# A change to a kernel

A Trainium2 kernel in raw Bass. Each change is traced through the code before it is run; then its result is given, and at the end why.

## The inputs

From the reference program:

~~~python
kernel_name = 'mk_xattn_seq_d2_seqx_r4_78b9ad'
~~~

The reference program's inputs, by name, type and shape:

~~~text
x: float32 [16, 128, 512]
ctx_2048: float32 [16, 128, 512]
L0_xattn_ln1_w: float32 [512]
L0_xattn_ln1_b: float32 [512]
L0_xattn_ln2_w: float32 [512]
L0_xattn_ln2_b: float32 [512]
L0_xattn_maa_x: float32 [512]
L0_xattn_maa_w1: float32 [512, 160]
L0_xattn_maa_w2: float32 [5, 32, 512]
L0_xattn_maa_stack: float32 [5, 512]
L0_xattn_time_decay: float32 [512]
L0_xattn_decay_w1: float32 [512, 64]
L0_xattn_decay_w2: float32 [64, 512]
L0_xattn_faaaa: float32 [32, 16]
L0_xattn_Wr: float32 [512, 512]
L0_xattn_Wk: float32 [512, 512]
L0_xattn_Wv: float32 [512, 512]
L0_xattn_Wg: float32 [512, 512]
L0_xattn_Wo: float32 [512, 512]
L0_xattn_gn_w: float32 [512]
L0_xattn_gn_b: float32 [512]
L0_xattn_ffn_maa_k: float32 [512]
L0_xattn_ffn_maa_r: float32 [512]
L0_xattn_ffn_Wk: float32 [512, 512]
L0_xattn_ffn_Wr: float32 [512, 512]
L0_xattn_ffn_Wv: float32 [512, 512]
L1_xattn_ln1_scale: float32 [512]
L1_xattn_ln1_offset: float32 [512]
L1_xattn_wq1: float32 [512, 2048]
L1_xattn_bq1: float32 [2048]
L1_xattn_wk1: float32 [512, 2048]
L1_xattn_bk1: float32 [2048]
L1_xattn_wv1: float32 [512, 2048]
L1_xattn_bv1: float32 [2048]
L1_xattn_wo1: float32 [2048, 512]
L1_xattn_bo1: float32 [512]
L1_xattn_bias_k1: float32 [1, 1, 16, 128]
L1_xattn_bias_v1: float32 [1, 1, 16, 128]
L1_xattn_ln2_scale: float32 [512]
L1_xattn_ln2_offset: float32 [512]
L1_xattn_wq2: float32 [512, 2048]
L1_xattn_bq2: float32 [2048]
L1_xattn_wk2: float32 [512, 2048]
L1_xattn_bk2: float32 [2048]
L1_xattn_wv2: float32 [512, 2048]
L1_xattn_bv2: float32 [2048]
L1_xattn_wo2: float32 [2048, 512]
L1_xattn_bo2: float32 [512]
L1_xattn_bias_k2: float32 [1, 1, 16, 128]
L1_xattn_bias_v2: float32 [1, 1, 16, 128]
L1_xattn_ln_mlp_scale: float32 [512]
L1_xattn_ln_mlp_offset: float32 [512]
L1_xattn_w_fc1: float32 [512, 2048]
L1_xattn_b_fc1: float32 [2048]
L1_xattn_w_fc2: float32 [2048, 512]
L1_xattn_b_fc2: float32 [512]
~~~

## The kernel

This version passes the check below. Parts that the changes do not touch are left out, as marked.

~~~python
import math
from contextlib import ExitStack
import numpy as np
import concourse.bass as bass
from concourse import mybir
ALU = mybir.AluOpType
ACT = mybir.ActivationFunctionType
AX = mybir.AxisListType.X
F32 = mybir.dt.float32
FR = mybir.dt.float32r
P = 128
B, L, E = 16, 128, 512
EC = E // P
NQ = B // 4
QT = 4 * L
# ... lines 16 to 24 left out
VEC = {n: i * EC for i, n in enumerate(VEC_NAMES)}
# ... lines 26 to 33 left out
def mm3(pe, out, lhs, rhs, first, last):
    pe.matmul(out, lhs[0], rhs[0], start=first, stop=False)
    pe.matmul(out, lhs[0], rhs[1], start=False, stop=False)
    return pe.matmul(out, lhs[1], rhs[0], start=False, stop=last)
# ... lines 38 to 45 left out
def layernorm_dve(v, x4, xn4, stats, mv, std, rstd, bn_done, stats_ready, std_ready, xn0_ready, n, link):
# ... lines 47 to 49 left out
    for b in range(4):
        v.tensor_scalar(xn4[:, b, :], x4[:, b, :], mv[:, b, 0:1], rstd[:, b:b + 1], ALU.subtract,
                        ALU.mult).then_inc(xn0_ready, 1)
def time_mix(nc, io, x2, common):
    MIX = [None, 1, 2, 0, 3, 4]
    STEPS = 32
    with ExitStack() as ctx:
# ... lines 57 to 67 left out
        vec, ident, eps, xq, xres, raw = [common[n] for n in ("vec", "ident", "eps", "xq", "xres", "raw")]
# ... lines 69 to 82 left out
        lora2p = sb("lora2p", [96, 5, E], FR)
# ... lines 84 to 100 left out
        h5 = sb("h5", [P, QT])
# ... lines 102 to 104 left out
        rr, packed = shared("rr", [P, EC, QT], "packed", [96, 4, QT])
        kk, h5_split = shared("kk", [P, EC, 4, L + 1], "h5_split", [P, 4, QT])
# ... lines 107 to 112 left out
        first_in, const_in = sem("first_in"), sem("const_in")
        wv_in, wkr_in, spread_in, late_in = sem("wv_in"), sem("wkr_in"), sem("spread_in"), sem("late_in")
        w_hi_ready, w_ready = sem("w_hi_ready"), sem("w_ready")
# ... lines 116 to 122 left out
        lora_full, lora_out, hl_hi, hl_lo = sem("lora_full"), sem("lora_out"), sem("hl_hi"), sem("hl_lo")
        pack_in = [sem("pack_in%d" % s) for s in range(3)]
# ... lines 125 to 134 left out
        y_ready, wo_full = sem("y_ready"), sem("wo_full")
        def flat(tile):
            return tile[:, :, :, :].rearrange("p a b c -> p (a b c)")[:, 0:4 * QT].rearrange("p (a b) -> p a b", a=4)
        def place(j, c):
            return (j - 1) * 4 + c if j < 3 else 16 + c if j == 4 else 8 + 2 * c + (j == 5)
        def quad3(ap):
            return ap.rearrange("p (b t) -> p b t", b=4)
        state = [flat(xn)[:, 0:2, :], flat(xn)[:, 2:4, :]]
        prod = [xf[:, 0:2, :], xf[:, 2:4, :], sx[:, 0:2, :], sx[:, 2:4, :]]
        h4 = ew[0:LORA, :]
        xnT = [vb[:, c, :] for c in range(EC)]
        gn = [pj[0], pj[0], pj[0], mx[1]]
        head_sum = grs
        raw_lora2 = wd[:].rearrange("p c b t -> p c (b t)")[0:96, :, :]
        raw_lora2_last = flat(vv)[0:96, 2:3, :]
        FIRST = (("vec", vec), ("ident", ident), ("prev1", prev), ("lora1", lora1), ("dec1", dec1))
        N_FIRST = 16 * len(FIRST)
        CONSTS = (("head_sum", head_sum), ("centre", centre), ("head_mean4", head_mean4), ("unpack", unpack), ("pick_k", pick_k), ("spread_v", spread_v),
                  ("dec2", dec2))
        N_CONST = 16 * len(CONSTS)
        block = ctx.enter_context(nc.Block())
        @block.sync
        def _(sp):
            def load_x(q, b):
                sp.dma_start(xq[:, b, :], io["x"][bass.ds(q * 4 + b, 1)].rearrange("a t e -> (a t) e")).then_inc(x_in[b // 3], 16)
            for b in range(4):
                load_x(0, b)
            for name, tile in FIRST:
                sp.dma_start(tile[:], io[name]).then_inc(first_in, 16)
            sp.dma_start(wv[:], io["l0w"][0]).then_inc(wv_in, 16)
            sp.dma_start(raw_lora2, io["lora2r"][:, 0:4, :]).then_inc(spread_in, 16)
            sp.dma_start(raw_lora2_last, io["lora2r"][:, 4:5, :]).then_inc(spread_in, 16)
            for name, tile in CONSTS:
                sp.dma_start(tile[:], io[name]).then_inc(const_in, 16)
            def store(q):
                sp.wait_ge(res_added, q * 4 + 4)
                sp.dma_start(x2[bass.ds(q * 4, 4)].rearrange("b t e -> t b e"), xres[:]).then_inc(x2_out, 16)
            def load_rows(q):
                sp.wait_ge(xn0_ready, q * 4)
                for b in range(4):
                    load_x(q, b)
            def load_states(q):
                if q > 0:
# ... lines 178 to 186 stand in the diff
                sp.wait_ge(x2_out, q * 16 + 16)
                sp.dma_start(xres[:], io["x"][bass.ds(q * 4, 4)].rearrange("b t e -> t b e")).then_inc(res_in, 16)
                if q < NQ - 2:
                    load_rows(q + 2)
                if q < NQ - 1:
                    load_states(q + 1)
                    store(q)
            sp.wait_ge(xn0_ready, NQ * 4)
            sp.dma_start(xq[:], x2[0:4].rearrange("b t e -> t b e")).then_inc(x_in[0], 16)
            sp.dma_start(common["prev0"][:], io["prev0"]).then_inc(cm_first_in, 16)
            for w, (full, count) in enumerate(((v_full, NQ * 4), (k_full, NQ * 4), (r_full, NQ * 4))):
                sp.wait_ge(full, count)
                sp.dma_start((wv, wk, wr)[w], io["l0w"][5 + w]).then_inc(cm_first_in, 16)
            store(NQ - 1)
        @block.gpsimd
        def _(gp):
            gp.memset(eps[:], EPS).then_inc(ready, 1)
            gp.memset(rest[:], 0.0).then_inc(x2_out, 16)
            def pack(s, m):
                hi, lo = (h5_split[32 * m:32 * m + 32, 0, :], h5_split[32 * m:32 * m + 32, 1, :]) if m < 4 else (
                    h5_split[0:LORA, 2, :], h5_split[0:LORA, 3, :])
                for k, part in enumerate((hi, hi, lo)):
                    gp.dma_start(packed[32 * k:32 * k + 32, s % 4, :], part).then_inc(pack_in[min(s, 2)], 16)
            def receptance_key(q, f):
# ... lines 211 to 218 left out
                gp.tensor_tensor(quad3(h5[:]), quad3(rr[:, f, :]), kk[:, f, :, 1:L + 1], ALU.mult).then_inc(rk_ready, 1)
            def value_lo(q, c):
                gp.wait_ge(v_hi_ready, q * 3 + c)
                gp.tensor_tensor(quad3(v_lo[:, c % 2, :]), vv[:, c, :, 0:L], quad3(v_hi[:, c % 2, :]), ALU.subtract).then_inc(v_split_ready, 1)
            def bonus(q, f):
                gp.wait_ge(bonus_out, q * 4 + (f + 1))
                if f < 2 and q > 0:
                    gp.wait_ge(cent_full, q * 4)
                gp.tensor_tensor(quad3(bb[:, f % 2, :]), quad3(ew[:]), vv[:, f, :, 1:L + 1], ALU.mult).then_inc(bonus_used, 1)
            def gate_mix(q, c):
                gp.wait_ge(xg_mixed, q * 4 + (c + 1))
                gp.tensor_tensor(xg[:, c, :], xg[:, c, :], sx[:, c, :], ALU.mult).then_inc(xg_ready, 1)
                gp.wait_ge(xg_ready, q * 8 + (2 * c + 1))
                gp.tensor_tensor(quad3(xg[:, c, :]), quad3(xg[:, c, :]), xn[:, c, :, 1:L + 1], ALU.add).then_inc(xg_ready, 1)
            def add_bonus(q, f):
                gp.wait_ge(att_ready, q * 4 + (f + 1))
                gp.wait_ge(bonus_used, q * 8 + (f * 2 + 2 if f < 3 else 6))
                gp.tensor_tensor(h5[:], h5[:], bb[:, f % 2, :], ALU.add).then_inc(bonus_used, 1)
            gp.wait_ge(w_ready, 1)
            gp.memset(wd[:], 0.0).then_inc(ready, 1)
# ... lines 239 to 246 stand in the diff
                pack(4, MIX[5])
                if q == 0:
                    gp.wait_ge(w_hi_ready, 2)
                    gp.memset(vv[:, :, :, 0:1], 0.0).then_inc(pad_ready, 1)
                for s in range(3):
                    gp.wait_ge(pack_in[s], (q + 1) * (48, 48, 144)[s])
                gp.memset(kk[:, :, :, 0:1], 1.0).then_inc(pad_ready, 1)
                for c in range(EC):
                    gate_mix(q, c)
                gp.wait_ge(xf_ready, q * 20 + 20)
                receptance_key(q, 0)
                for t in range(STEPS):
                    if t >= 4:
                        gp.wait_ge(rs_used, q * STEPS + (t - 3))
                    gp.wait_ge(scanned, q * (3 * STEPS) + 3 * (t + 1))
                    g = t // 8
                    gp.tensor_tensor(prod[t % 4], state[t % 2], rr[:, g:g + 1, :].broadcast_to([P, 2, QT]), ALU.mult).then_inc(rs_ready, 1)
                    for f in reversed(range(EC)):
                        if t == 8 * f - 1:
                            receptance_key(q, f)
                        if t == 8 * f + 2:
                            bonus(q, f)
                        if t == 8 * f + 10:
                            add_bonus(q, f)
                        if f > 0 and t == 8 * f - 4:
# ... lines 272 to 274 left out
        def _(act):
            def roots(q):
                act.wait_ge(stats_ready, q + 1)
                act.activation(std[:, :], mv[:, :, 1], ACT.Sqrt, bias=eps[:]).then_inc(std_ready, 1)
# ... lines 279 to 284 left out
                act.wait_ge(xnT_full, q * 4 + (c + 1))
                act.activation(xn[:, c, :, 1:L + 1], quad3(xnT[c]), ACT.Identity,
                               bias=vec[:, VEC["ln1_b"] + c:VEC["ln1_b"] + c + 1],
                               scale=vec[:, VEC["ln1_w"] + c:VEC["ln1_w"] + c + 1]).then_inc(xn_ready, 1)
            def attended(q, f):
                act.wait_ge(rs_used, q * STEPS + 8 * (f + 1))
                if f < 3:
                    act.wait_ge(bonus_full, q * 4 + (f + 2))
                act.activation(h5[:], mx[f % 2][:], ACT.Copy).then_inc(att_ready, 1)
            def square(q, f):
                act.wait_ge(cent_full, q * 4 + (f + 1))
                if f < 3:
                    act.wait_ge(bonus_used, q * 8 + (2 * f + 2))
                act.activation(ew[:], mx[f % 2][:], ACT.Square).then_inc(cent_out, 1)
                w = VEC["gn_w"] + f
                act.activation(vv[:, f, :, 1:L + 1], quad3(mx[f % 2][:]), ACT.Identity, scale=vec[:, w:w + 1]).then_inc(cent_out, 1)
            def deviation(q, f):
# ... lines 302 to 307 stand in the diff
                act.activation(h5_split[:, 0, :], h5[:], ACT.Copy).then_inc(hl_hi, 1)
                act.wait_ge(lora_full, q * 3 + 2)
# ... lines 310 to 319 stand in the diff
            def body(q, first, last=False):
                def decay(f):
                    act.wait_ge(decay_full, q * 4 + (f + 1))
                    if first and f == 0:
                        act.wait_ge(ready, 2)
                    if f > 0:
                        act.wait_ge(decay_out, q * 8 + 2 * f)
                    else:
                        act.wait_ge(hl_lo, q * 2 + 2)
                    col = VEC["time_decay"] + f
                    act.activation(ew[:], pj[(1 + f) % 2][:], ACT.Exp, bias=vec[:, col:col + 1]).then_inc(decay_out, 1)
                    act.wait_ge(decay_out, q * 8 + (2 * f + 1))
                    act.activation(wd[:, f, :, 1:L], quad3(ew[:])[:, :, 0:L - 1], ACT.Exp, scale=-1.0).then_inc(decay_out, 1)
                def value(f):
                    act.wait_ge(v_full, q * 4 + (f + 1))
                    if first and f == 0:
                        act.wait_ge(pad_ready, 1)
                    act.activation(vv[:, f, :, 1:L + 1], quad3(pj[1][:]), ACT.Copy).then_inc(v_free, 1)
                def receptance(f):
                    act.wait_ge(r_full, q * 4 + (f + 1))
                    if f == 0:
                        act.wait_ge(mx_full, q * 20 + 20)
                    act.activation(rr[:, f, :], pj[1][:], ACT.Copy).then_inc(r_free, 1)
                def key(f):
                    act.wait_ge(k_full, q * 4 + (f + 1))
                    if f == 0:
                        for s in range(3):
                            act.wait_ge(pack_in[s], (q + 1) * (48, 48, 144)[s])
                    act.activation(kk[:, f, :, 1:L + 1], quad3(pj[1][:]), ACT.Copy).then_inc(k_free, 1)
                def value_hi(c):
                    act.wait_ge(v_free, q * 4 + (c + 1))
                    act.activation(quad3(v_hi[:, c % 2, :]), vv[:, c, :, 0:L], ACT.Copy).then_inc(v_hi_ready, 1)
                def bonus(f):
                    act.wait_ge(bonus_full, q * 4 + (f + 1))
                    act.activation(ew[:], pj[0][:], ACT.Copy).then_inc(bonus_out, 1)
                def gate(f):
                    act.wait_ge(g_full, q * 4 + (f + 1))
                    act.activation(gg[:, f, :], pj[1][:], ACT.Silu).then_inc(g_ready, 1)
                def gate_mix(c):
                    act.wait_ge(mx_full, q * 20 + (place(5, c) + 1))
                    if c == 0 and not first:
                        act.wait_ge(g_full, q * 4)
                    s = VEC["stack%d" % MIX[5]] + c
                    act.activation(xg[:, c, :], mx[1][:], ACT.Identity, bias=vec[:, s:s + 1]).then_inc(xg_mixed, 1)
                decay(0)
                decay(1)
                gate_mix(0)
                gate_mix(1)
# ... lines 368 to 372 left out
                if first:
                    act.wait_ge(const_in, N_CONST)
                    act.activation(spread_r[:], spread_v[:], ACT.Copy).then_inc(w_hi_ready, 1)
                key(0)
                act.wait_ge(s0_in, q * 16 + 16)
                for t in range(STEPS):
                    act.wait_ge(vb_full, q * STEPS + (t + 1))
                    d = 2 * (t % 8)
                    act.activation(vb[:, 2 * (t % 2):2 * (t % 2) + 2, 0:QT:L], s0[:, t // 8, d:d + 2, :], ACT.Copy).then_inc(s0_set, 1)
                    if t == 1:
                        receptance(0)
                    for f in range(EC):
# ... lines 385 to 400 left out
                            deviation(q, f)
                        if not last and t == (20, 22, 24, 28)[f]:
                            norm_apply(q + 1, f)
                    if not last and t == 15:
                        roots(q + 1)
            def joint(q):
                for c in range(EC):
                    if c < 2:
                        act.wait_ge(rs_ready, q * STEPS + (STEPS - 1 + c))
                    normalised(q + 1, c)
                attended(q, 3)
                square(q, 3)
                deviation(q, 3)
                front(q + 1, False)
            def closing(q):
                attended(q, 3)
                roots(NQ)
# ... lines 418 to 423 stand in the diff
            act.wait_ge(first_in, N_FIRST)
            for c in range(EC):
                normalised(0, c)
            front(0, True)
            body(0, True)
            joint(0)
            with act.Fori(1, NQ - 1) as q:
                body(q, False)
                joint(q)
            body(NQ - 1, False, True)
            closing(NQ - 1)
        @block.vector
        def _(v):
            def norm_stats(q, b):
                if b == 0:
                    v.wait_ge(x_in[0], q * 48 + 48)
                elif b == 3:
# ... lines 441 to 455 left out
            def shift(q):
# ... lines 457 to 460 left out
                for c in range(EC):
                    v.wait_ge(xn_ready, q * 4 + (c + 1))
                    v.tensor_tensor(quad3(sx[:, c, :]), xn[:, c, :, 0:L], xn[:, c, :, 1:L + 1], ALU.subtract).then_inc(sx_ready, 1)
# ... lines 464 to 467 left out
            def mix(q, j, c, first=False):
                s = VEC["stack%d" % MIX[j]] + c
                n, own = place(j, c), (j - 1) * 4 + c + 1
                if j > 1 and c == 0 and not first:
# ... lines 472 to 478 left out
            def mixes(q, j, first=False):
                for c in range(EC):
                    mix(q, j, c, first)
            def hidden_lo(q):
                v.wait_ge(hl_hi, q * 2 + 1)
                v.tensor_tensor(h5_split[:, 1, :], h5[:], h5_split[:, 0, :], ALU.subtract).then_inc(hl_lo, 1)
            def hidden_lo_last(q):
                v.wait_ge(hl_hi, q * 2 + 2)
                v.tensor_tensor(h5_split[0:LORA, 3, :], h4, h5_split[0:LORA, 2, :], ALU.subtract).then_inc(hl_lo, 1)
# ... lines 488 to 504 left out
            def body(q, first, last=False):
                for c in range(EC):
                    mix(q, 4, c, first)
                    if first:
                        norm_stats(q + 1, c)
                if first:
# ... lines 511 to 514 left out
                for t in range(STEPS):
# ... lines 516 to 521 left out
                    v.tensor_tensor(pair4, pair4, kk[:, g:g + 1, :, 0:L].broadcast_to([P, 2, 4, L]), ALU.mult).then_inc(scanned, 1)
# ... lines 523 to 533 left out
                    if not last and t == 17:
                        norm_scale(q + 1)
                    if not last and t == 18:
# ... lines 537 to 561 left out
            def next_rows():
# ... lines 563 to 568 left out
                for b in range(4):
                    v.tensor_scalar(xq[:, b, :], xq[:, b, :], mv[:, b, 0:1], rstd[:, b:b + 1], ALU.subtract,
                                    ALU.mult).then_inc(cm_first_in, 1)
            def closing(q):
                gated(q, 2)
                next_rows()
                inverse(q, 3)
                gated(q, 3)
                residual(q)
            v.memset(std[:], 1.0)
            for b in range(4):
                norm_stats(0, b)
            norm_gather(0)
            norm_scale(0)
            norm_shift(0)
            v.wait_ge(first_in, N_FIRST)
            shift(0)
            v.wait_ge(const_in, N_CONST)
# ... lines 587 to 597 stand in the diff
            body(0, True)
            joint(0)
            for q in range(1, NQ - 1):
                body(q, False)
                joint(q)
            body(NQ - 1, False, True)
            closing(NQ - 1)
        @block.tensor
        def _(pe):
            def mix(q, j, c):
                n = place(j, c)
                if j == 5 and c > 0 or j == 4 and c == 1:
                    pe.wait_ge(xg_mixed, q * 4 + (c if j == 5 else 4))
                elif n >= 2:
                    pe.wait_ge(xf_ready, q * 20 + (4 + (n - 1 if n < 9 else 8 if n == 9 else 8 + c if j == 3 else 12 if c == 0 else 11 + c)))
                if c == 0:
                    pe.wait_ge(pack_in[min(j - 1, 2)], (q + 1) * (48, 48, 144)[min(j - 1, 2)])
                pe.matmul(mx[n % 2][:], lora2p[:, j - 1, c * P:(c + 1) * P], packed[:, (j - 1) % 4, :], start=True, stop=True).then_inc(mx_full, 1)
            def transposes(q, c):
                pe.wait_ge(xn0_ready, q * 4 + 4)
                for b in range(4):
                    ins = pe.transpose(xnT[c][:, b * P:(b + 1) * P], xa[:, b, c * P:(c + 1) * P], ident[:])
                ins.then_inc(xnT_full, 1)
            def lora(q, k, c):
                pe.wait_ge(xf_ready, q * 20 + (c + 1))
                rows = (P, LORA)[k]
                ins = pe.matmul(pj[1 - k][0:rows, :], lora1[:, c, k * P:k * P + rows], xf[:, c, :], start=c == 0, stop=c == EC - 1)
                if c == EC - 1:
                    ins.then_inc(lora_full, 1)
            def decay_in(q, c):
                if c == 0:
                    pe.wait_ge(lora_out, q * 3 + 1)
                pe.wait_ge(xf_ready, q * 20 + (4 + c + 1))
                ins = pe.matmul(pj[1][:], dec1[:, c, :], xf[:, c, :], start=c == 0, stop=c == EC - 1)
                if c == EC - 1:
                    ins.then_inc(lora_full, 1)
            def accumulate(q, t):
# ... lines 635 to 643 left out
            def centred(q, f):
                pe.wait_ge(bonus_used, q * 8 + (2 * f + 3 if f < 3 else 8))
                pe.matmul(mx[f % 2][:], centre[:], h5[:], start=True, stop=True).then_inc(cent_full, 1)
# ... lines 647 to 665 left out
            def decays(q, f):
# ... lines 667 to 670 left out
                for k in range(2):
                    pe.matmul(pj[(1 + k) % 2][:], dec2[64 * k:64 * k + 64, (f + k) * P:(f + k + 1) * P], h5[64 * k:64 * k + 64, :],
                              start=True, stop=True).then_inc(decay_full, 1)
            def body(q, first):
                def bonus(f):
                    pe.wait_ge(rk_ready, q * 4 + (f + 1))
                    if f == 0:
                        pe.wait_ge(decay_out, q * 8 + 8)
                        if first:
                            pe.wait_ge(w_ready, 1)
# ... lines 681 to 684 left out
                    pe.matmul(pj[0][:], head_sum_u[:, f, :], h5[:], start=True, stop=True).then_inc(bonus_full, 1)
                def spread(t):
# ... lines 687 to 689 left out
                    if t == 0:
                        pe.wait_ge(v_free, q * 4 + 1)
                        if not first:
                            pe.wait_ge(res_added, q * 4)
                    elif t > 0 and t % 8 == 0:
                        pe.wait_ge(v_split_ready, q * 3 + g)
                        if first and g == 1:
                            pe.wait_ge(w_hi_ready, 3)
# ... lines 698 to 701 left out
                            k = 32 * (2 * (t % 2) + e)
                            ins = pe.matmul(vb[:, 2 * (t % 2) + e, :], spread_v[k:k + 32, u, :], vv[k:k + 32, 0, :, 0:L], start=True, stop=True)
                    else:
                        for part in (v_hi, v_lo):
                            for e in range(2):
                                k = 32 * (2 * (t % 2) + e)
                                ins = pe.matmul(vb[:, 2 * (t % 2) + e, :], spread_r[k:k + 32, u, :], part[k:k + 32, g % 2, :],
                                                start=part is v_hi, stop=part is v_lo)
                    ins.then_inc(vb_full, 1)
                def project(w, x, f, chunks, full):
                    for c in chunks:
                        ins = pe.matmul(pj[1][:], w[:, c, f * P:(f + 1) * P], x[:, c, :], start=c == 0, stop=c == EC - 1)
                    if EC - 1 in chunks:
                        ins.then_inc(full, 1)
                def value(f, chunks):
                    if 0 in chunks:
                        if f == 0:
                            pe.wait_ge(decay_out, q * 8 + 5)
                            pe.wait_ge(xf_ready, q * 20 + 12)
                            if first:
                                pe.wait_ge(wv_in, 16)
                        elif f == 1:
                            pe.wait_ge(r_free, q * 4 + 1)
                        else:
                            pe.wait_ge(g_ready, q * 4 + (f - 1))
                    project(wv, xv, f, chunks, v_full)
                def key(f, chunks):
                    if 0 in chunks:
                        pe.wait_ge(v_free, q * 4 + (f + 1))
                        if f == 0:
                            pe.wait_ge(xf_ready, q * 20 + 16)
                            if first:
                                pe.wait_ge(wkr_in, 32)
                    project(wk, xk, f, chunks, k_full)
                def receptance(f, chunks):
                    if 0 in chunks:
                        pe.wait_ge(k_free, q * 4 + (f + 1))
                        if f == 0:
                            pe.wait_ge(xf_ready, q * 20 + 20)
                    project(wr, xr, f, chunks, r_full)
                def gate(f, chunks):
                    if 0 in chunks:
# ... lines 744 to 749 left out
                        if first and f == 0:
# ... lines 751 to 791 left out
            def joint(q):
# ... lines 793 to 804 left out
                lora(n, 0, 0)
                centred(q, 3)
                lora(n, 0, 1)
                variance(q, 3)
                lora(n, 0, 2)
                first_output(q, 2)
                lora(n, 0, 3)
                unpacks(q, 3)
                pe.wait_ge(y_ready, q * 8 + 6)
                lora(n, 1, 0)
                lora(n, 1, 1)
                first_output(q, 3)
                lora(n, 1, 2)
                lora(n, 1, 3)
# ... lines 819 to 835 left out
                mix(n, 2, 3)
                output(q, 2, 0)
                output(q, 2, 1)
                decays(n, 0)
                mix(n, 3, 0)
                mix(n, 5, 0)
                output(q, 2, 2)
                output(q, 2, 3)
                mix(n, 3, 1)
                mix(n, 5, 1)
                output(q, 3, 0)
                decays(n, 2)
                output(q, 3, 1)
                mix(n, 3, 2)
                mix(n, 5, 2)
                output(q, 3, 2)
                output(q, 3, 3)
# ... lines 853 to 861 stand in the diff
                mix(0, 1, 1)
                mix(0, 1, 2)
                decay_in(0, 0)
                mix(0, 1, 3)
                decay_in(0, 1)
                mix(0, 2, 0)
                decay_in(0, 2)
                mix(0, 2, 1)
                decay_in(0, 3)
                mix(0, 2, 2)
                mix(0, 2, 3)
                decays(0, 0)
                mix(0, 3, 0)
                mix(0, 5, 0)
                mix(0, 3, 1)
                mix(0, 5, 1)
                decays(0, 2)
# ... lines 879 to 897 left out
            pe.wait_ge(first_in, N_FIRST)
# ... lines 899 to 906 left out
def channel_mix(nc, io, x2, x3, common, early):
    with ExitStack() as ctx:
# ... lines 909 to 914 left out
        vec, ident, eps, prev, xq, xres = [common[n] for n in ("vec", "ident", "eps", "prev0", "xq", "xres")]
# ... lines 916 to 933 left out
        first_in, x2_out, x3_out = common["cm_first_in"], common["x2_out"], common["x3_out"]
        N_FIRST = 16 * 4 + 4
        w_hi_ready, w_ready = sem("w_hi_ready"), sem("w_ready")
# ... lines 937 to 946 left out
        def _(sp):
            sp.wait_ge(x2_out, NQ * 16 + 16)
            def load_and_store(q, more):
                if more:
                    if isinstance(q, int):
# ... lines 952 to 957 left out
                if not more:
# ... lines 959 to 963 left out
                    sp.dma_start(early["sv"][:], io["wv"][0]).then_inc(early["wv_in"], 16)
# ... lines 965 to 976 left out
        def _(act):
            def split_w(j):
                act.wait_ge(first_in, N_FIRST)
                act.activation(w_hi[:, j], raw[j][:], ACT.Copy).then_inc(w_hi_ready, 1)
            def roots(q):
                act.wait_ge(stats_ready, q + 1)
                act.activation(std[:, :], mv[:, :, 1], ACT.Sqrt, bias=eps[:]).then_inc(std_ready, 1)
# ... lines 984 to 989 left out
            def mix_hi(q, j):
                for c in range(EC):
                    act.wait_ge(xf_ready, q * 8 + (4 * j + c + 1))
                    act.activation(x_hi[j][:, c, :], xf[j][:, c, :], ACT.Copy).then_inc(hi_ready, 1)
            def square(q):
# ... lines 995 to 997 left out
                for c in range(EC):
                    act.wait_ge(k2_ready, q * 4 + (c + 1))
                    act.activation(k2_hi[:, c, :], xf[0][:, c, :], ACT.Copy).then_inc(k2_hi_ready, 1)
# ... lines 1001 to 1010 left out
            act.wait_ge(w_ready, 3)
# ... lines 1012 to 1022 left out
        def _(v):
            def split_w(j):
                v.wait_ge(w_hi_ready, j + 1)
                v.tensor_tensor(w_lo[:, j], raw[j][:], w_hi[:, j], ALU.subtract).then_inc(w_ready, 1)
# ... lines 1027 to 1037 left out
            def shift(q):
                v.tensor_copy(xn[:, :, :, 0], prev[:, :, bass.ds(q * 4, 4)]).then_inc(prev_ready, 1)
                v.wait_ge(prev_ready, q + 1)
                for c in range(EC):
                    v.wait_ge(xn_ready, q * 4 + (c + 1))
                    v.tensor_tensor(sx[:, c, :].rearrange("p (b t) -> p b t", b=4), xn[:, c, :, 0:L],
                                    xn[:, c, :, 1:L + 1], ALU.subtract).then_inc(sx_ready, 1)
            def mix(q, j, name):
# ... lines 1046 to 1051 left out
                for c in range(EC):
                    v.wait_ge(hi_ready, q * 8 + (4 * j + c + 1))
                    v.tensor_tensor(x_lo[j][:, c, :], xf[j][:, c, :], x_hi[j][:, c, :], ALU.subtract).then_inc(split_ready, 1)
            def first_mix():
                v.tensor_copy(xn[:, :, :, 0], prev[:, :, 0:4]).then_inc(prev_ready, 1)
                v.wait_ge(prev_ready, 1)
                for c in range(EC + 1):
                    if c < EC:
                        v.wait_ge(xn_ready, c + 1)
                        v.tensor_tensor(sx[:, c, :].rearrange("p (b t) -> p b t", b=4), xn[:, c, :, 0:L],
                                        xn[:, c, :, 1:L + 1], ALU.subtract).then_inc(sx_ready, 1)
# ... lines 1063 to 1067 left out
                    if c > 0:
                        v.wait_ge(hi_ready, c)
                        v.tensor_tensor(x_lo[0][:, c - 1, :], xf[0][:, c - 1, :], x_hi[0][:, c - 1, :], ALU.subtract).then_inc(split_ready, 1)
            def square(q):
# ... lines 1072 to 1074 left out
                for c in range(EC):
                    v.wait_ge(k2_hi_ready, q * 4 + (c + 1))
                    v.tensor_tensor(k2_lo[:, c, :], xf[0][:, c, :], k2_hi[:, c, :], ALU.subtract).then_inc(k2_split_ready, 1)
# ... lines 1078 to 1086 left out
            v.wait_ge(first_in, N_FIRST)
# ... lines 1088 to 1105 left out
        def _(pe):
# ... lines 1107 to 1135 left out
            transpose(xq, first_in, [N_FIRST] * 4)
            pe.wait_ge(xn_ready, 4)
            pe.wait_ge(w_ready, 1)
# ... lines 1139 to 1145 left out
            with pe.Fori(0, NQ - 1) as q:
                pe.wait_ge(w_ready, 2)
# ... lines 1148 to 1150 left out
                pe.wait_ge(w_ready, 3)
# ... lines 1152 to 1155 left out
def cross_attend(nc, io, x3, out, common, early):
# ... lines 1157 to 1167 left out
    with ExitStack() as ctx:
# ... lines 1169 to 1180 left out
        vec, ident, eps = common["vec"], common["ident"], common["eps"]
# ... lines 1182 to 1199 left out
        for h, n in enumerate(("ca_xres1", "raw")):
# ... lines 1201 to 1216 left out
        uT = [[alias("u%d_%s" % (i, part), [P, QT], at[n] + (4096, 6144)[k], FR) for k, part in enumerate(("hi", "lo"))]
              for i, n in enumerate(("xq", "xres"))]
# ... lines 1219 to 1224 left out
        const_in, dv_in, wk_in, wv_in, c_in = [early[n] for n in ("const_in", "dv_in", "wk_in", "wv_in", "c_in")]
# ... lines 1226 to 1247 left out
        class Unit:
            def __init__(self, h, st, g, quad):
# ... lines 1250 to 1261 left out
                self.last = isinstance(g, int) and (h, st, g, quad) == (1, 1, G - 1, 1)
# ... lines 1263 to 1280 left out
        def more_sums(C):
            return not isinstance(C.g, int) or C.g == 1
# ... lines 1283 to 1292 left out
        def whole(engine, first, second, plain_slot, slot, turn, mlp_turn, mlp_second, mlp_slot, mlp_last):
            first()
# ... lines 1295 to 1310 left out
        def _(sp):
# ... lines 1312 to 1345 left out
            for h in range(2):
                for i in range(16):
# ... lines 1348 to 1353 left out
                    if more:
                        sp.wait_ge(wv_split, kv + 1)
                        sp.dma_start(sv[:], io["wv"][(kv + 1) % 16]).then_inc(wv_in, 16)
# ... lines 1357 to 1392 left out
        def _(gp):
            def value_bias(i):
# ... lines 1395 to 1397 left out
                gp.tensor_tensor(dv[:], bvr[:, 0, :], bvr[:, 1, :], ALU.subtract).then_inc(dv_ready, 1)
# ... lines 1399 to 1406 left out
            def weight_sums(C):
# ... lines 1408 to 1414 left out
                gp.tensor_tensor(ws_raw[:, 1], ws_raw[:, 0], a11, ALU.subtract).then_inc(ws_step, 1)
                gp.tensor_tensor(ws[0][:, 1], ws_raw[:, 0], a11, ALU.subtract).then_inc(ws_step, 1)
                gp.wait_ge(ws_step, n + 3)
                gp.tensor_tensor(ws_raw[:, 2], a12, ws_raw[:, 1], ALU.subtract).then_inc(ws_step, 1)
                gp.tensor_tensor(ws[0][:, 2], a12, ws_raw[:, 1], ALU.subtract).then_inc(ws_step, 1)
                gp.wait_ge(ws_step, n + 6)
                gp.tensor_tensor(ws[1][:], ws_raw[:], ws[0][:], ALU.subtract).then_inc(ws_step, 1)
            def weight_sum_in_place(C):
                a11, a21 = sq[:, 0:2, 0:P], sq[:, 0:2, P:2 * P]
                hi, lo, raw = [t[:, 0:2, P:2 * P] for t in (wq[0], wq[1], wq_raw)]
                gp.tensor_tensor(raw, a11, a21, ALU.subtract).then_inc(ws_step, 1)
                gp.tensor_tensor(hi, a11, a21, ALU.subtract).then_inc(ws_step, 1)
                gp.wait_ge(ws_step, C.ws * 10 + 9)
                gp.tensor_tensor(lo, raw, hi, ALU.subtract).then_inc(ws_step, 1)
# ... lines 1429 to 1455 left out
        def _(act):
            def split_q(i, k):
                act.wait_ge(wq_in, (i + 1) * 16)
                act.activation(wq[0][:, :, k * P:(k + 1) * P], sq[:, :, k * P:(k + 1) * P], ACT.Copy).then_inc(wq_hi, 1)
            def split_q_fast(i):
                act.wait_ge(wq_in, (i + 1) * 16)
                act.activation(wq[0][:, 2:4, P:2 * P], sq[:, 2:4, P:2 * P], ACT.Copy).then_inc(wq_hi, 1)
            def p1_out(C, out, bank):
                act.wait_ge(fast_full, C.fast * 7 + 1)
                act.activation(out, ps[:, bank, 0:HALF], ACT.Copy).then_inc(p1_read, 1)
            def split_one(w, raw, w_in, w_hi, i):
                act.wait_ge(w_in, (i + 1) * 16)
                act.activation(w[0][:], raw[:], ACT.Copy).then_inc(w_hi, 1)
# ... lines 1469 to 1472 left out
            def rows_hi(C):
# ... lines 1474 to 1477 left out
                act.activation(t12[C.h][0][:, C.quad], t12_raw[C.h][:, C.quad], ACT.Copy).then_inc(t_hi, 1)
                act.wait_ge(t_raw, C.rows * 4 + 3)
                act.activation(t4[0][:, C.quad], t4_raw[:, C.quad], ACT.Copy).then_inc(t_hi, 1)
                act.wait_ge(t_raw, C.rows * 4 + 4)
                act.activation(h2[0][:, 0:2, at:at + HALF], third(C), ACT.Copy).then_inc(t_hi, 1)
# ... lines 1483 to 1498 left out
            def roots(ln):
                act.wait_ge(stats_ready, ln)
                act.activation(std[:, :], mv[:, :, 1], ACT.Sqrt, bias=eps[:]).then_inc(std_ready, 1)
            def norm_hi(ln, st, quad):
# ... lines 1503 to 1507 left out
                for c in range(EC):
# ... lines 1509 to 1512 left out
                    act.activation(h2[0][:, c, quad * QT:(quad + 1) * QT], lt[:, c, :], ACT.Copy).then_inc(h_hi, 1)
            def ctx_hi(n):
                quad = n % 2
                act.wait_ge(c_in[quad], n // 2 * 16 + 16)
                act.activation(c2[0][:, :, quad * QT:(quad + 1) * QT], xres[1][:, quad * 4:quad * 4 + 4, :], ACT.Copy).then_inc(c_hi, 1)
            def first():
# ... lines 1519 to 1521 left out
                for c in range(EC):
                    act.activation(c2[0][:, c, 0:QT], xres[1][:, c, :], ACT.Copy).then_inc(c_hi, 1)
                split_one(wv, sv, wv_in, wv_hi, 0)
# ... lines 1525 to 1548 left out
            def plain_slot(A, C):
                exps(A, 0)
                query_out(C, 0, BANK_Q)
                if C.quad == 0:
                    split_one(wv, sv, wv_in, wv_hi, C.wkv)
# ... lines 1554 to 1568 left out
            def slot(A, C):
                exps(A, 0)
                if C.quad == 0:
                    split_one(wv, sv, wv_in, wv_hi, C.wkv)
# ... lines 1573 to 1585 left out
                if C.last:
                    exps(C, 0)
                context_hi(A, 0)
                if C.quad == 1 and not C.last:
                    split_one(wk, sk, wk_in, wk_hi, C.wkv + 1)
                context_hi(A, 1)
                if C.last:
                    exps(C, 1)
            def turn(A, C):
                exps(A, 0)
                key_out(C, 0)
                split_one(wv, sv, wv_in, wv_hi, C.wkv)
# ... lines 1598 to 1605 left out
            def mlp_turn(A, C, M):
                if C is not None:
# ... lines 1608 to 1610 left out
                    split_one(wv, sv, wv_in, wv_hi, C.wkv)
# ... lines 1612 to 1617 left out
            def gelus(M, k):
                act.wait_ge(q_full, M.plain + (k + 1))
                if not (isinstance(M.g, int) and M.m == 0 and k == 0):
# ... lines 1621 to 1625 left out
                act.activation(M.u[k][0][:], gelu[:, k, :], ACT.Copy).then_inc(gelu_step, 1)
# ... lines 1627 to 1654 left out
            whole(act, first, second, plain_slot, slot, turn, mlp_turn, mlp_second, mlp_slot, mlp_last)
        @block.vector
        def _(v):
            def split_q(i, k):
                v.wait_ge(wq_hi, i * 2 + (k + 1))
                v.tensor_tensor(wq[1][:, :, k * P:(k + 1) * P], sq[:, :, k * P:(k + 1) * P], wq[0][:, :, k * P:(k + 1) * P],
                                ALU.subtract).then_inc(wq_split, 1)
            def split_q_fast(i):
                v.wait_ge(wq_hi, i * 2 + 2)
                v.tensor_tensor(wq[1][:, 2:4, P:2 * P], sq[:, 2:4, P:2 * P], wq[0][:, 2:4, P:2 * P], ALU.subtract).then_inc(wq_split, 1)
# ... lines 1665 to 1689 left out
            def row_raws(C):
# ... lines 1691 to 1700 left out
                v.tensor_tensor(one, b12, b11, ALU.subtract).then_inc(t_raw, 1)
                v.wait_ge(t_raw, n + 1)
                v.tensor_tensor(two, b22, one, ALU.subtract).then_inc(t_raw, 1)
                v.wait_ge(t_raw, n + 2)
                v.tensor_tensor(t4_raw[:, C.quad], b21, two, ALU.subtract).then_inc(t_raw, 1)
            def third_raw(C):
# ... lines 1707 to 1710 left out
                v.tensor_tensor(third(C), lt[:, 2:4, HALF:QT], lt[:, 0:2, HALF:QT], ALU.subtract).then_inc(t_raw, 1)
            def rows_lo(C, parts=(0, 1, 2)):
# ... lines 1713 to 1716 left out
                for part in parts:
                    lo, raw, hi = pieces[part]
                    v.wait_ge(t_hi, C.rows * 3 + (part + 1))
                    v.tensor_tensor(lo, raw, hi, ALU.subtract).then_inc(t_split, 1)
            def split_one(w, raw, w_hi, w_split, i):
                v.wait_ge(w_hi, i + 1)
                v.tensor_tensor(w[1][:], raw[:], w[0][:], ALU.subtract).then_inc(w_split, 1)
            def value_out(C, i):
                v.wait_ge(v_full, C.n * 2 + (i + 1))
                v.wait_ge(dv_ready, C.wkv + 1)
                v.tensor_tensor(vT[C.quad][:, 2 * i:2 * i + 2, :], ps[:, BANK_O + i, :].rearrange("p (b m) -> p b m", b=2),
                                dv[:].rearrange("p (a m) -> p a m", a=1).broadcast_to([P, 2, 256]), ALU.subtract).then_inc(v_out, 1)
# ... lines 1729 to 1748 left out
            def context_lo(A, hd):
                v.wait_ge(ct_hi, A.n * 2 + (hd + 1))
                v.scalar_tensor_tensor(out=cT[hd][1][:], in0=ps[:, CTX_BANKS[hd], :], scalar=head_col(A, "bias_v", hd),
                                       in1=cT[hd][0][:], op0=ALU.add, op1=ALU.subtract).then_inc(ct_split, 1)
# ... lines 1753 to 1769 left out
            def norm_apply(ln, h, quad):
# ... lines 1771 to 1776 left out
                for b in range(4):
                    v.tensor_scalar(lt[:, b, :], xres[h][:, quad * 4 + b, :], mv[:, b, 0:1], rstd[:, b:b + 1], ALU.subtract,
                                    ALU.mult).then_inc(xn0_ready, 1)
            def norm_lo(ln, st, quad, U, added=0):
# ... lines 1781 to 1784 left out
                for c in range(EC):
# ... lines 1786 to 1788 left out
                    v.tensor_tensor(h2[1][:, c, quad * QT:(quad + 1) * QT], lt[:, c, :], h2[0][:, c, quad * QT:(quad + 1) * QT],
                                    ALU.subtract).then_inc(h_split, 1)
            def ctx_lo(n):
                v.wait_ge(c_hi, n + 4)
                quad = n % 2
                v.tensor_tensor(c2[1][:, :, quad * QT:(quad + 1) * QT], xres[1][:, quad * 4:quad * 4 + 4, :],
                                c2[0][:, :, quad * QT:(quad + 1) * QT], ALU.subtract).then_inc(c_split, 1)
            def first():
                C = Unit(0, 0, 0, 0)
                split_one(wk, sk, wk_hi, wk_split, 0)
                for c in range(EC):
                    v.wait_ge(c_hi, c + 1)
                    v.tensor_tensor(c2[1][:, c, 0:QT], xres[1][:, c, :], c2[0][:, c, 0:QT], ALU.subtract).then_inc(c_split, 1)
# ... lines 1802 to 1865 left out
            def slot(A, C):
# ... lines 1867 to 1887 left out
                if C.last:
# ... lines 1889 to 1933 left out
            def gelu_lo(M, k):
                v.wait_ge(gelu_step, M.m * 4 + (2 * k + 2))
                v.tensor_tensor(M.u[k][1][:], gelu[:, k, :], M.u[k][0][:], ALU.subtract).then_inc(u_split, 1)
# ... lines 1937 to 2004 left out
            whole(v, first, second, plain_slot, slot, turn, mlp_turn, mlp_second, mlp_slot, mlp_last)
        @block.tensor
        def _(pe):
            def query(C, hd, bank):
                pe.wait_ge(q_out, C.n * 2 + (hd if bank == BANK_Q else 0))
                pe.wait_ge(wq_split, C.wq * 2 + (hd + 1))
                for c in range(EC):
                    if isinstance(C.g, int) and C.g == 0:
# ... lines 2013 to 2073 left out
            def context(A, hd):
                pe.wait_ge(pt_in[hd], A.n * 16 + 16)
                pe.wait_ge(v_out, A.n * 2 + 2)
                if not (isinstance(A.g, int) and A.n == 0):
# ... lines 2078 to 2082 left out
            def outputs(U, lhs, w, values=None, batches=range(4)):
                pe.wait_ge(wo_split, w + 1)
                for b in batches:
                    if values is not None and b < 2:
                        pe.wait_ge(v_out, values + (b - 1))
                    if b > 0 or not (isinstance(U.g, int) and U.o == 0):
# ... lines 2089 to 2105 left out
            def first():
# ... lines 2107 to 2154 left out
            def slot(A, C):
# ... lines 2156 to 2163 left out
                if C.last:
# ... lines 2165 to 2170 left out
                if C.last:
# ... lines 2172 to 2176 left out
            def hidden(M, k):
                pe.wait_ge(wq_split, M.wq * 2 + (k + 1))
                for c in range(EC):
                    if isinstance(M.g, int) and M.g == 0:
# ... lines 2181 to 2228 left out
            whole(pe, first, second, plain_slot, slot, turn, mlp_turn, mlp_second, mlp_slot, mlp_last)
def build(nc, io, out):
    x2 = nc.dram_tensor("x2_dram", (B, L, E), F32, kind="Internal").ap()
    x3 = nc.dram_tensor("x3_dram", (B, L, E), F32, kind="Internal").ap()
    with ExitStack() as whole:
# ... lines 2234 to 2241 left out
        common = {"vec": sb("vec", [P, NV]), "ident": sb("ident", [P, P]), "eps": sb("eps", [P, 1]),
# ... lines 2243 to 2246 left out
        early = {"hv": sb("ca_hv", [P, 11 * NH]), "ctx": placed("ca_xres1", [P, 8, E]), "sk": sb("ca_sk", [P, EC, 256]),
                 "sv": sb("ca_sv", [P, EC, 256]), "bvr": sb("ca_bvr", [P, 2, 256]),
                 "c_in": [sem("c_in%d" % quad) for quad in range(2)],
                 "wk_in": sem("wk_in"), "wv_in": sem("wv_in"), "dv_in": sem("dv_in"), "const_in": sem("const_in"),
# ... lines 2251 to 2320 left out
~~~

## The check

Each version is built for the chip and then run in the instruction-level simulator with its race detector on. The run must end, and the outputs must be finite and agree with the reference within bounds. A version can fail by a data race, a semaphore race, a deadlock, NaN or inf, wrong values, a read of memory that it has not written, or a refusal by the build. The simulator fills memory that was never written with NaN and refuses most reads of bytes that still belong to an earlier tile.

## Change 1, to the kernel above

~~~diff
--- before.py
+++ after.py
@@ -178,9 +178,15 @@
                     sp.wait_ge(s0_set, q * STEPS)
                 sp.dma_start(s0[:], io["s0"][bass.ds(q, 1)].rearrange("a p c d b -> (a p) c d b")).then_inc(s0_in, 16)
             load_states(0)
+            load_rows(1)
+            sp.wait_ge(hl_hi, 1)
+            sp.wait_ge(hl_lo, 1)
+            for s in range(4):
+                m = 32 * MIX[s + 1]
+                for k, part in enumerate((0, 0, 1)):
+                    sp.dma_start(rr[32 * k:32 * k + 32, s, :], flat(kk)[m:m + 32, part, :]).then_inc(pack_in[min(s, 2)], 16)
             sp.dma_start(wk[:], io["l0w"][1]).then_inc(wkr_in, 16)
             sp.dma_start(wr[:], io["l0w"][2]).then_inc(wkr_in, 16)
-            load_rows(1)
             sp.dma_start(wg[:], io["l0w"][3]).then_inc(late_in, 16)
             sp.dma_start(wo[:], io["l0w"][4]).then_inc(late_in, 16)
             for q in range(NQ):
@@ -239,8 +245,9 @@
             for q in range(NQ):
                 gp.wait_ge(hl_hi, q * 2 + 1)
                 gp.wait_ge(hl_lo, q * 2 + 1)
-                for s in range(4):
-                    pack(s, MIX[s + 1])
+                if q > 0:
+                    for s in range(4):
+                        pack(s, MIX[s + 1])
                 gp.wait_ge(hl_hi, q * 2 + 2)
                 gp.wait_ge(hl_lo, q * 2 + 2)
                 gp.wait_ge(mx_full, q * 20 + 4)
@@ -302,6 +309,10 @@
                 act.wait_ge(var_full, q * 4 + (f + 1))
                 act.activation(grs[:], gn[f][:, 0:P], ACT.Sqrt, bias=eps[:]).then_inc(gstd_ready, 1)
             def front(q, first):
+                if first:
+                    act.wait_ge(spread_in, 32)
+                    act.activation(lora2p[:, 0:4, :], raw_lora2, ACT.Copy).then_inc(w_hi_ready, 1)
+                    act.activation(lora2p[:, 4:5, :], raw_lora2_last, ACT.Copy).then_inc(w_hi_ready, 1)
                 act.wait_ge(lora_full, q * 3 + 1)
                 act.activation(h5[:], pj[1][:], ACT.Tanh).then_inc(lora_out, 1)
                 act.wait_ge(lora_out, q * 3 + 1)
@@ -310,10 +321,6 @@
                 act.activation(h4, pj[0][0:LORA, :], ACT.Tanh).then_inc(lora_out, 1)
                 act.wait_ge(lora_out, q * 3 + 2)
                 act.activation(h5_split[0:LORA, 2, :], h4, ACT.Copy).then_inc(hl_hi, 1)
-                if first:
-                    act.wait_ge(spread_in, 32)
-                    act.activation(lora2p[:, 0:4, :], raw_lora2, ACT.Copy).then_inc(w_hi_ready, 1)
-                    act.activation(lora2p[:, 4:5, :], raw_lora2_last, ACT.Copy).then_inc(w_hi_ready, 1)
                 act.wait_ge(lora_full, q * 3 + 3)
                 act.wait_ge(hl_lo, q * 2 + 1)
                 act.activation(h5[:], pj[1][:], ACT.Tanh).then_inc(lora_out, 1)
@@ -418,6 +425,7 @@
                 square(q, 3)
                 deviation(q, 3)
             act.wait_ge(ready, 1)
+            act.activation(h5[:, 0:1], eps[:], ACT.Sqrt)
             roots(0)
             for b in range(4):
                 norm_apply(0, b)
@@ -587,11 +595,12 @@
             for f in range(EC):
                 u = VEC["faaaa"] + f
                 v.tensor_scalar(head_sum_u[:, f, :], head_sum[:], vec[:, u:u + 1], None, ALU.mult)
+            v.wait_ge(w_hi_ready, 2)
+            v.tensor_tensor(lora2p[32:64, 0:2, :], raw_lora2[32:64, 0:2], lora2p[32:64, 0:2, :], ALU.subtract)
             hidden_lo(0)
+            v.tensor_tensor(lora2p[32:64, 2:4, :], raw_lora2[32:64, 2:4], lora2p[32:64, 2:4, :], ALU.subtract)
+            v.tensor_tensor(lora2p[32:64, 4:5, :], raw_lora2_last[32:64], lora2p[32:64, 4:5, :], ALU.subtract).then_inc(w_ready, 1)
             hidden_lo_last(0)
-            v.wait_ge(w_hi_ready, 2)
-            v.tensor_tensor(lora2p[32:64, 0:4, :], raw_lora2[32:64], lora2p[32:64, 0:4, :], ALU.subtract)
-            v.tensor_tensor(lora2p[32:64, 4:5, :], raw_lora2_last[32:64], lora2p[32:64, 4:5, :], ALU.subtract).then_inc(w_ready, 1)
             mixes(0, 1)
             mixes(0, 2, True)
             mixes(0, 3, True)
@@ -853,9 +862,9 @@
             def opening():
                 for c in range(EC):
                     transposes(0, c)
-                for c in range(EC):
-                    lora(0, 0, c)
-                    lora(0, 1, c)
+                for k in range(2):
+                    for c in range(EC):
+                        lora(0, k, c)
                 pe.wait_ge(const_in, N_CONST)
                 pe.wait_ge(w_ready, 1)
                 mix(0, 1, 0)
~~~

### Trace

1. Hunks in order.
- SP: `load_rows(1)` moves ahead of `wk`/`wr`. Two waits and 12 DMAs are added, writing `rr[32k:32k+32, s, :]` from `flat(kk)[m:m+32, part, :]` onto `pack_in[0..2]`.
- Pool: `pack(0..3)` runs only for q > 0.
- ACT `front`: the two `lora2p` copies (on `w_hi_ready`) move ahead of `lora_full`.
- ACT start: a Sqrt of `eps` into `h5[:, 0:1]`, with no increment.
- DVE: the `lora2p` subtractions are split 0:2, 2:4, 4:5 around `hidden_lo(0)`. `w_ready` stays on the last.
- PE `opening`: the loras run k-outer instead of c-outer.

2. Are the new DMA addresses those of the old pack? `shared("rr", [P, EC, QT], "packed", [96, 4, QT])` gives both names rows of 4*512 elements, so `rr[.., s, :]` covers `packed[.., s, :]` for s = 0..3. `kk` has 4*4*129 = 2064 elements per partition. `flat` takes the first 2048 and cuts them into 4 x 512, which is the layout of `h5_split`. `MIX[1..4]` = 1, 2, 0, 3, so m = 32, 64, 0, 96. The old `pack` used `h5_split[32m:32m+32, 0 or 1, :]` with parts hi, hi, lo. The new parts (0, 0, 1) are the same. Destinations 0:32, 32:64 and 64:96 match. The body of `shared` is left out, but the pair shapes are equal in the needed range and the names are used as aliases in the printed code.

3. Is an SP DMA legal here? The Trainium skill's DMA page says casts need the Pool queue and that a float32r destination always casts. The new lines avoid `packed` and `h5_split` and use `rr` and `kk`, which carry ordinary elementwise operands. The dtypes inside `shared` are not printed. If both first names are plain fp32, it is a byte copy and legal on SP. The values were already rounded when ACT and DVE wrote `h5_split`, so the bits PE reads through `packed` are the same. Neither DMA steps partitions in a later dim. The dtype itself stays unseen.

4. Are the source bytes ready? SP waits `hl_hi` >= 1 and `hl_lo` >= 1. `hl_hi` 1 comes from `act.activation(h5_split[:, 0, :], h5[:], ACT.Copy)`, `hl_lo` 1 from `hidden_lo(0)` writing `h5_split[:, 1, :]`. The second increments write slots 2 and 3, which these DMAs do not read. Closed.

5. Can the source or destination be overwritten too early? `kk` is next written by Pool's `memset(kk[:, :, :, 0:1], 1.0)` and ACT's `key(0)`. Both wait all three `pack_in` at 48, 48, 144. Counts for q = 0: s = 0 gives 3*16 = 48, s = 1 gives 48, s = 2 and 3 give 96 from SP, and `pack(4)` gives 48 from Pool, 144 in all. A wait on 144 needs every one of them, so no partial sum satisfies it. `pack(4)` writes slot 4 % 4 = 0, the slot SP filled for s = 0. Pool waits `mx_full` >= 4 first. Those four matmuls come after PE's `pack_in[0]` >= 48, so both SP's write and PE's reads are finished. `receptance(0)` writes `rr` after `mx_full` 20. Closed.

6. Do q = 1 increments mix with q = 0 waits? Pool's q = 1 packs follow its own waits on 48, 48, 144. PE's q = 1 waits are 96, 96, 288, which the q = 0 total alone does not meet. The q = 0 waiters, PE `mix(0, j, 0)` and ACT `key(0)`, precede the q = 1 `hl_hi` 3 that Pool needs. For q = 3 the totals waited for are 192, 192, 576. Closed.

7. Can SP's blocking wait make a cycle? Before it SP has issued x of quad 0, FIRST, `wv`, both `lora2r` loads, CONSTS and `load_states(0)`. `load_rows(1)` waits `xn0_ready` >= 4, which needs only quad 0's norm. For `hl_hi` 1: ACT needs `spread_in` 32 (already issued), then `lora_full` 1, from PE's k = 0, c = 3, from `xf_ready` 4, from `shift(0)`. For `hl_lo` 1: DVE needs `const_in` (issued), `w_hi_ready` 2 (ACT, before its lora wait) and `hl_hi` 1. None of these wants `wk`, `wr`, `wg` or `wo`. Their users wait `wkr_in` 32 and later loads, reached in `body`, after the mixes of `opening`. No cycle.

8. Does the earlier `load_rows(1)` overwrite `xq` in use? The guard `xn0_ready` >= 4 covers the four `norm_apply(0, b)`. PE transposes read `xa`, whose allocation is left out. The guard is unchanged; only the loads queued before it differ. `x_in` counts 48 and 16 per quad are unaltered.

9. Do the moved ACT copies read landed data? `spread_in` 32 covers two DMAs of 16. `raw_lora2` lies in `wd`, `raw_lora2_last` in `vv`. Pool clears `wd` only after `w_ready` 1, and its `vv` memset comes later in the same Pool program. DVE's last subtraction carries `w_ready`, and the Trainium skill gives the VectorE queue as strict FIFO, so the 0:2 and 2:4 pieces precede it. Pieces 0:2, 2:4 and 4:5 cover all five planes once, each reading `lora2p` after `w_hi_ready` 2. PE waits `w_ready` 1 before `mix(0, 1, 0)`. The partitions start at 32 in both inputs. Closed.

10. Could `w_hi_ready` be confused? The increments are 1, 2 from `front`, and 3 from `spread_r` in `body`, all on ACT in that order. Waits on 2 and 3 keep their meaning.

11. The added Sqrt: `act.wait_ge(ready, 1)` stands directly before it and `gp.memset(eps[:], EPS).then_inc(ready, 1)` is the first `ready` increment, so `eps` is written. Shapes are [P,1] and [P,1]. Is `h5[:, 0:1]` a write-write hazard with the Tanh into `h5`? Both are on ACT, strict FIFO. Between them `roots(0)` increments `std_ready`, DVE consumes it, and the chain returns through `xf_ready` and `lora_full` to ACT before the Tanh. Nothing reads `h5` in between. The value is overwritten in full. Closed.

12. PE order: k = 0 finishes `pj[1]` first, giving `lora_full` 1. k = 1 fills `pj[0]`, giving 2. ACT reads `pj[1]` after 1 and `pj[0]` after 2. Before, the k = 0, c = 3 matmul also came ahead of a k = 1 one, so 1 and 2 keep their meaning. ACT may now read `pj[1]` while PE writes `pj[0]`; a [P,512] fp32 output fills one bank, so they are different banks. `decay_in(0, 0)` writes `pj[1]` again only after `lora_out` 1. `xf` is still needed by k = 1; a DVE rewrite for the decay mix must take in the `mx` result of `mix(0, 1, c)`, which PE issues after all loras. Closed, with the DVE mix lines partly left out.

13. Weighing. No fault is found in ordering, counts or addresses. The riskiest access is the SP write through `rr` from `flat(kk)`. Its data order closes on `sp.wait_ge(hl_lo, 1)` and its reuse on the `pack_in` waits at 48, 48, 144. What remains is the unprinted dtype of the aliases and any builder rule on reading the bytes as float32r. The forecast is a pass.

Verdict before the run: it passes the check (chance of passing: 86 in 100).

### Result

The version read memory that it had not written, or went out of bounds.

~~~text
RuntimeError: Attempt to read data for sbuf tensor tm_kk (id: 50) accessed memory that's potentially conflicting with
  - tm_h5_split_50 (line 63, 
~~~

## Why change 1 failed

Another version passed the same check. Against the failing version (the hunks that bear on the fault; 5 others are left out):

~~~diff
--- before.py
+++ after.py
@@ -184,7 +191,7 @@
             for s in range(4):
                 m = 32 * MIX[s + 1]
                 for k, part in enumerate((0, 0, 1)):
-                    sp.dma_start(rr[32 * k:32 * k + 32, s, :], flat(kk)[m:m + 32, part, :]).then_inc(pack_in[min(s, 2)], 16)
+                    sp.dma_start(packed[32 * k:32 * k + 32, s, :].bitcast(F32), h5_split[m:m + 32, part, :].bitcast(F32)).then_inc((first_in, spread_in, wv_in)[min(s, 2)], 16)
             sp.dma_start(wk[:], io["l0w"][1]).then_inc(wkr_in, 16)
             sp.dma_start(wr[:], io["l0w"][2]).then_inc(wkr_in, 16)
             sp.dma_start(wg[:], io["l0w"][3]).then_inc(late_in, 16)
~~~

The rule comes from the message and from the check's statement that it refuses most reads of bytes still belonging to an earlier tile: a read such as this DMA's must use the name that owns the bytes. For quad 0, ACT writes `h5_split[:, 0, :]` and `hidden_lo(0)` writes `h5_split[:, 1, :]`. The new SP DMA then reads the same bytes as `flat(kk)[m:m+32, part, :]`. The first read of `kk` therefore meets bytes held by `tm_h5_split_50`, as the message says, although `hl_hi` and `hl_lo` order it. `rr` for `packed` has the same flaw: the DMAs write `rr[32 * k:32 * k + 32, s, :]` and the mix matmuls read `packed`. The run stopped before that.

In the repair's DMA, `h5_split[m:m + 32, part, :].bitcast(F32)` is the source and `packed[...]`, also bitcast, the destination. That cures both names. The bitcasts avoid the cast that the Trainium skill's DMA page ties to a float32r destination and allows only from GpSimd. The DMA's increments also move from `pack_in` to other semaphores; no run shows that sharing `pack_in` failed.

Only the checker objects to this read, likely. The trace's layout count holds (2048 of 2064 elements, 4 x 512), the partitions go through dim 0, and the waits order the data, so a chip would probably copy the intended bytes. The failing version was not run on a chip.

The trace in hindsight. Step 2 went wrong. It compared addresses and closed on "the names are used as aliases in the printed code". It never asked under which name the bytes were last written. Step 4 came closest: it named the writers as `h5_split[:, 0, :]` and `h5_split[:, 1, :]`, yet settled only the order. The check's own text, which refuses "most reads of bytes that still belong to an earlier tile", set beside `kk, h5_split = shared(...)` and `flat(kk)[m:m+32, part, :]`, would have shown it. No write to `kk` precedes that DMA. Step 3 took the plain names as a way round the float32r cast without seeing that this very choice moves the read to another name. Step 13 ranked the right access riskiest but closed it on order alone.

Steps 9 and 11 cite strict FIFO; in step 9 `w_ready` on the last subtraction covers the two earlier pieces, and in step 11 the chain back to ACT orders the two writes. The Trainium skill warns that the DRAIN is not a data-visibility fence. The original code relied on the same order between its two subtractions, and the message names `tm_kk` and `tm_h5_split_50`, so this is not the reported fault. The semaphore totals recount correctly.

To carry over. When a change reads or writes aliased SBUF through a second name, such as `kk` for `h5_split`, list the name of the last writer before each read. Equal addresses and correct waits do not satisfy this simulator.
